# A change to a kernel

A Trainium2 kernel in Tile. Each change is traced through the code before it is run; then its result is given, and at the end why.

## The inputs

The reference program's inputs, by name, type and shape:

~~~text
x: float32 [8, 512, 256]
cond_1024: float32 [8, 256]
mask_BxS_bk1: bool [8, 512]
L0_cond_Wq: float32 [256, 256]
L0_cond_bq: float32 [256]
L0_cond_Wk: float32 [256, 256]
L0_cond_bk: float32 [256]
L0_cond_Wv: float32 [256, 256]
L0_cond_bv: float32 [256]
L0_cond_Wo: float32 [256, 256]
L0_cond_bo: float32 [256]
L0_cond_Wln1: float32 [256, 512]
L0_cond_bln1: float32 [512]
L0_cond_Wln2: float32 [256, 512]
L0_cond_bln2: float32 [512]
L0_cond_W1: float32 [256, 1024]
L0_cond_b1: float32 [1024]
L0_cond_W2: float32 [1024, 256]
L0_cond_b2: float32 [256]
L1_cond_W_mod: float32 [256, 1536]
L1_cond_b_mod: float32 [1536]
L1_cond_W_qkv: float32 [256, 3072]
L1_cond_W_out: float32 [1024, 256]
L1_cond_b_out: float32 [256]
L1_cond_W1: float32 [256, 1024]
L1_cond_b1: float32 [1024]
L1_cond_W2: float32 [1024, 256]
L1_cond_b2: float32 [256]
L2_cond_qkv_w: float32 [768, 256]
L2_cond_qkv_b: float32 [768]
L2_cond_proj_w: float32 [256, 256]
L2_cond_proj_b: float32 [256]
L2_cond_fc1_w: float32 [1024, 256]
L2_cond_fc1_b: float32 [1024]
L2_cond_fc2_w: float32 [256, 1024]
L2_cond_fc2_b: float32 [256]
L2_cond_ada_w: float32 [1536, 256]
L2_cond_ada_b: float32 [1536]
L3_cond_norm1_w: float32 [256]
L3_cond_norm1_b: float32 [256]
L3_cond_norm2_w: float32 [256]
L3_cond_norm2_b: float32 [256]
L3_cond_adaln1_W: float32 [256, 768]
L3_cond_adaln1_b: float32 [768]
L3_cond_adaln2_W: float32 [256, 768]
L3_cond_adaln2_b: float32 [768]
L3_cond_in_proj_W: float32 [256, 1024]
L3_cond_conv_w: float32 [512, 1, 4]
L3_cond_conv_b: float32 [512]
L3_cond_x_proj_W: float32 [512, 80]
L3_cond_dt_proj_W: float32 [16, 512]
L3_cond_dt_proj_b: float32 [512]
L3_cond_A_log: float32 [512, 32]
L3_cond_Dp: float32 [512]
L3_cond_out_proj_W: float32 [512, 256]
L3_cond_w1: float32 [256, 384]
L3_cond_w2: float32 [256, 384]
L3_cond_w3: float32 [384, 256]
~~~

## The kernel

This version passes the check below. Parts that the changes do not touch are left out, as marked.

~~~python
from contextlib import ExitStack
import concourse.bass as bass
import concourse.tile as tile
from concourse import mybir
from concourse._compat import with_exitstack
F32 = mybir.dt.float32
U8 = mybir.dt.uint8
AF = mybir.ActivationFunctionType
ALU = mybir.AluOpType
AX = mybir.AxisListType
PSUM = bass.MemoryType.PSUM
B, L, D = 8, 512, 256
N_STATE, D_IN, DT_RANK = 32, 512, 16
N_Q, N_G = D_IN // 32, N_STATE // 4
NEG = 1.0e9
# ... lines 16 to 21 stand in the diff
    ("bmod0", 8), ("bq0", 4), ("bk0", 4), ("bo0", 2), ("b10", 8), ("b20", 2),
    ("bmod1", 12), ("bo1", 2), ("b11", 8), ("b21", 2),
    ("bmod2", 12), ("bq2", 4), ("bk2", 4), ("bo2", 2), ("b12", 8), ("b22", 2),
    ("bmod3", 12), ("n1w", 2), ("n1b", 2), ("n2w", 2), ("n2b", 2),
    ("convw", 16), ("convb", 4), ("dtb", 4), ("Dp", 4),
]
VEC = {}
for _n, _k in _VECS:
    VEC[_n] = (sum(k for _, k in VEC.values()), _k)
N_VEC = sum(k for _, k in _VECS)
class Cfg:
    def __init__(self, layer, hd, pad, n_groups, eps, gelu, mods):
        self.layer, self.hd, self.pad, self.n_groups = layer, hd, pad, n_groups
        self.hpc = 128 // pad
        self.nh = 4 * self.hpc
        self.qscale = float(hd) ** -0.5
        self.eps, self.gelu = eps, gelu
        self.sh1, self.sc1, self.g1, self.sh2, self.sc2, self.g2 = mods
CFGS = [
    Cfg(0, 16, 32, 1, 1e-5, AF.Gelu, (2, 0, None, 6, 4, None)),
    Cfg(1, 64, 64, 2, 1e-5, AF.Gelu, (0, 2, 4, 6, 8, 10)),
    Cfg(2, 16, 32, 1, 1e-6, AF.Gelu_apprx_tanh, (0, 2, 4, 6, 8, 10)),
]
def run_interleaved(*gens):
# ... lines 46 to 59 stand in the diff
    cpool = ctx.enter_context(tc.tile_pool(name="cpool", bufs=1))
    base = cpool.tile([128, C_BASE], F32, tag="base", name="base")
    nc.sync.dma_start(base, t["cst"][:, 0:C_BASE])
    ident = base[:, C_ID : C_ID + 128]
    mean_w = base[:, C_MEAN : C_MEAN + 128]
    vec = cpool.tile([128, N_VEC], F32, tag="vec", name="vec")
    nc.sync.dma_start(vec, t["vec"])
    eps_t = {}
    for e in (1e-5, 1e-6):
        eps_t[e] = cpool.tile([128, 1], F32, tag=f"eps{e}", name="eps_t")
        nc.vector.memset(eps_t[e], e)
    def vcol(name, i):
        o, k = VEC[name]
        assert i < k
        return vec[:, o + i : o + i + 1]
    dram = ctx.enter_context(tc.tile_pool(name="dram", bufs=1, space=bass.MemoryType.DRAM))
    x_mid = {
        (l, b): dram.tile([D, L], F32, tag=f"xm{l}_{b}", name="x_mid") for l in range(3) for b in range(B)
    }
    modT = []
    for l, n in enumerate((8, 12, 12, 12)):
        modT.append(cpool.tile([128, n, B], F32, tag=f"mod{l}", name="modT"))
    cT = cpool.tile([128, 2, B], F32, tag="cT", name="cT")
    sT = cpool.tile([128, 2, B], F32, tag="sT", name="sT")
    sc3 = [cpool.tile([128, 2, B], F32, tag=f"sc3{i}", name="sc3") for i in range(2)]
    sh3 = [cpool.tile([128, 2, B], F32, tag=f"sh3{i}", name="sh3") for i in range(2)]
    def use_exp_ln(pin=True):
        with tc.high_priority():
# ... lines 88 to 118 stand in the diff
        apool = actx.enter_context(tc.tile_pool(name="apool", bufs=1))
        a2 = actx.enter_context(tc.tile_pool(name="a2", bufs=2))
        ps = actx.enter_context(tc.tile_pool(name="ps", bufs=1, space=PSUM))
        def bank():
            return ps.tile([128, L], F32, tag="s", name="s", bufs=7)
        nc.sync.dma_start(cT, t["cT"].rearrange("(k p) n -> p k n", p=128))
        nc.scalar.activation(sT, cT, AF.Silu)
        use_exp_ln()
        held = {"norm": False, "g": False}
        PASS, DONE = 0, 2
        def passes(n):
            for _ in range(n):
                yield PASS
        def modulation(l):
            n = modT[l].shape[1]
            src = cT if l == 0 else sT
            held["g"] = True
            w = apool.tile([128, 2, n * 128], F32, tag="g", name="wmod")
            for i in range(2):
                cs = slice(i * n * 64, (i + 1) * n * 64)
                (nc.sync if l else nc.scalar).dma_start(
                    w[:, :, cs], t[f"wmod{l}"][:, cs].rearrange("(k p) m -> p k m", p=128)
                )
            yield from passes(6)
            mp = bank()
            for m in range(n):
                for k in range(2):
                    nc.tensor.matmul(
                        mp[:, m * B : (m + 1) * B], w[:, k, m * 128 : (m + 1) * 128], src[:, k, :],
                        start=k == 0, stop=k == 1,
                    )
            held["g"] = False
            o = VEC[f"bmod{l}"][0]
            nc.vector.tensor_tensor(
                modT[l],
                mp[:, 0 : n * B].rearrange("p (m b) -> p m b", b=B),
                vec[:, o : o + n, None].to_broadcast([128, n, B]),
                ALU.add,
            )
            for c0 in (0, 4) if l == 0 else (2, 8):
                nc.vector.tensor_scalar(
                    modT[l][:, c0 : c0 + 2, :], modT[l][:, c0 : c0 + 2, :], 1.0, None, ALU.add
                )
            yield DONE
        def late_modulations():
            for l in range(1, 4):
                yield from modulation(l)
            for i, (w, bias, s0, h0) in enumerate((("n1w", "n1b", 2, 0), ("n2w", "n2b", 8, 6))):
                ow, ob = VEC[w][0], VEC[bias][0]
                bw = vec[:, ow : ow + 2, None].to_broadcast([128, 2, B])
                bb = vec[:, ob : ob + 2, None].to_broadcast([128, 2, B])
                s = modT[3][:, s0 : s0 + 2, :]
                nc.vector.tensor_tensor(sc3[i], s, bw, ALU.mult)
                nc.vector.tensor_tensor(sh3[i], s, bb, ALU.mult)
                nc.vector.tensor_tensor(sh3[i], sh3[i], modT[3][:, h0 : h0 + 2, :], ALU.add)
        x_of = {}
        def load_x(l, b):
            if (l, b) in x_of:
                return
            x = apool.tile([128, 2, L], F32, tag="x", name="x", bufs=5)
            src = x_mid[l - 1, b] if l else t["xT"][:, b * L : (b + 1) * L]
            nc.sync.dma_start(x, src.rearrange("(k p) n -> p k n", p=128))
# ... lines 181 to 184 left out
        def load_attn(cfg, g=0):
            l = cfg.layer
            src = t[f"wqkv{l}"].rearrange("(k p) m -> p k m", p=128)
            w = apool.tile([128, 2, 1536 if l == 1 else 768], F32, tag="wqkv", name="wqkv")
            if l == 1:
                for i in range(3):
                    o = i * 1024 + g * 512
                    nc.sync.dma_start(w[:, :, i * 512 : (i + 1) * 512], src[:, :, o : o + 512])
            else:
                for i in range(2):
                    pad = a2.tile([128, 2, L], F32, tag="p", name="pad", bufs=N_P)
                    nc.sync.dma_start(pad, src[:, :, i * 512 : (i + 1) * 512])
                    for k in range(2):
                        dst = w[:, k, i * 256 : (i + 1) * 256].rearrange("p (h r) -> p h r", r=16)
# ... lines 199 to 216 left out
                w = apool.tile(shape, F32, tag=tag, name="w_" + tag)
# ... lines 218 to 221 left out
        for _ in modulation(0):
# ... lines 223 to 227 left out
        for i, name in enumerate(("bq0", "bk0", "bq2", "bk2")):
            o = VEC[name][0]
            src = vec[:, o : o + 4].rearrange("p (k e) -> p e k", e=2)
            for e in range(2):
                nc.tensor.matmul(
                    bank0[64 * e : 64 * e + 64, 2 * i : 2 * i + 2], pick, src[:, e, :], start=True, stop=True,
                    tile_position=(0, 64 * e),
# ... lines 235 to 269 left out
        def rows(cfg, j):
            return slice(j * cfg.pad, (j + 1) * cfg.pad)
        class Dense:
# ... lines 273 to 276 left out
            def step(self, streams, i=0):
                while len(streams) > i:
                    r = next(streams[i], None)
                    if r is not None:
                        return r
                    streams.pop(i)
                return PASS
            def product(self, share=3):
                self.turn += 1
                late = self.turn % share
                n = PASS if late else self.step(self.preps)
                n = n or self.step(self.posts) or self.step(self.posts, 1)
                return n or (self.step(self.preps) if late else PASS)
# ... lines 290 to 299 left out
        dense = Dense()
        def normed(x, sc, sh, eps, tag):
            if tag == "b":
                yield from passes(2)
            xs = apool.tile([128, L], F32, tag="half" + tag, name="xs")
            nc.gpsimd.tensor_tensor(xs, x[:, 0, :], x[:, 1, :], ALU.add)
            yield from passes(2)
            mu = bank()
            nc.tensor.matmul(mu, mean_w, xs, start=True, stop=True)
            h = apool.tile([128, 2, L], F32, tag="h" + tag, name="h")
            sq = apool.tile([128, 2, L], F32, tag="sq", name="sq")
# ... lines 311 to 316 left out
            var = bank()
# ... lines 318 to 333 left out
        def prep(u):
            cfg, b, l = u.cfg, u.b, u.cfg.layer
            before = units[u.idx - 2] if u.idx > 1 else None
# ... lines 337 to 426 left out
        def attend_q(us):
# ... lines 428 to 440 left out
            def weights(u, it, ss):
# ... lines 442 to 444 left out
                sums = a2.tile([128, 2], F32, tag="sums", name="sums", bufs=4)
# ... lines 446 to 501 left out
        def attend_k(us):
            cfg = us[0].cfg
            steps = [(u, n) for u in us for n in range(16)]
# ... lines 505 to 575 left out
        def residual(cfg, b, m, p, bias, gate):
            x = x_of[cfg.layer, b][:, m, :]
            if gate is not None:
                gate = modT[cfg.layer][:, gate + m, b : b + 1]
# ... lines 580 to 588 left out
        def long_product(w, m, srcs, first=0):
# ... lines 590 to 596 left out
        def post(us):
            u = us[-1]
            cfg, b, l = u.cfg, u.b, u.cfg.layer
            while not u.weighed:
                yield PASS
            if u.b == 0 and l:
                load_out(cfg)
                yield from passes(4)
            wo, w1, w2 = W["wo"], W["w1"], W["w2"]
            if l != 1:
                yield from passes(2)
                p = bank()
                for qt in range(4):
                    nc.tensor.transpose(
                        p[:, qt * 16 : (qt + 1) * 16], u.s16[:, qt * 128 : (qt + 1) * 128], ident[0:16, 0:16]
# ... lines 612 to 615 left out
                nc.gpsimd.tensor_copy(wide, rec[:, :, None].to_broadcast([128, 64, 16]))
# ... lines 617 to 619 left out
                for k in range(2):
                    p = bank()
                    for qt in range(4):
                        nc.tensor.transpose(
                            p[:, qt * 128 : (qt + 1) * 128], wide[:, qt, k * 128 : (k + 1) * 128], ident
                        )
                    nc.vector.tensor_tensor(u.ot[k], u.ot[k], p, ALU.mult)
                    yield 1
                yield PASS
            srcs = [v.ot[c] for v in us for c in sorted(v.ot)]
# ... lines 630 to 633 left out
            mod = modT[l]
            while held["norm"]:
                yield PASS
            held["norm"] = True
            for h in normed(x_of[l, b], col(mod, cfg.sc2, b), col(mod, cfg.sh2, b), cfg.eps, "a"):
                if isinstance(h, int):
                    yield h
            while held["g"]:
                yield PASS
            held["g"] = True
            g = apool.tile([128, 8, L], F32, tag="g", name="g")
            for c in range(8):
                p = plain(w1, c * 128, h, 2)
                if c % 2:
                    nc.scalar.activation(g[:, c, :], p, AF.Identity, bias=vcol(f"b1{l}", c))
                else:
                    nc.vector.tensor_scalar(g[:, c, :], p, vcol(f"b1{l}", c), None, ALU.add)
                yield DONE
            yield PASS
            held["norm"] = False
            nc.scalar.activation(g, g, cfg.gelu)
            use_exp_ln(pin=False)
            dense.want += GELU
            yield from passes(2)
# ... lines 658 to 662 left out
            held["g"] = False
            nc.sync.dma_start(x_mid[l, b].rearrange("(k p) n -> p k n", p=128), x_of.pop((l, b)))
        with tc.manual_schedule(
            engines={
                nc.tensor.engine, nc.vector.engine, nc.scalar.engine, nc.gpsimd.engine, nc.sync.engine
            }
        ):
            dense.preps += [prep(u) for u in units]
            dense.prepared(units[0])
            dense.posts.append(late_modulations())
            for l, cfg in enumerate(CFGS):
                us = [u for u in units if u.cfg is cfg]
                dense.posts += [post(us[i : i + cfg.n_groups]) for i in range(0, len(us), cfg.n_groups)]
                (attend_q if l == 1 else attend_k)(us)
            while dense.posts:
# ... lines 678 to 699 stand in the diff
            nc.scalar.activation(
# ... lines 701 to 845 stand in the diff
        todo = []
        def run_due(turns):
            for i in range(len(todo)):
                todo[i][0] -= turns
            while todo and todo[0][0] <= 0:
                todo.pop(0)[1]()
# ... lines 852 to 972 stand in the diff
    a = {k: np.asarray(v) for k, v in i.items()}
    def pad_heads(w, axis, hd=16, pad=32):
        w = np.moveaxis(w, axis, 0)
        z = np.zeros((w.shape[0] // hd, pad) + w.shape[1:], w.dtype)
        z[:, :hd] = w.reshape((-1, hd) + w.shape[1:])
        return np.moveaxis(z.reshape((-1,) + w.shape[1:]), 0, axis)
    r = {}
    r["xT"] = a["x"].reshape(B * L, D).T
    r["cT"] = a["cond_1024"].T
    r["mask"] = a["mask_BxS_bk1"].reshape(1, B * L)
# ... lines 983 to 994 left out
    r["bv0"] = a["L0_cond_bv"].reshape(1, D)
    r["bv2"] = a["L2_cond_qkv_b"][512:768].reshape(1, D)
# ... lines 997 to 1002 left out
    r["w_in"] = a["L3_cond_in_proj_W"]
    wx = a["L3_cond_x_proj_W"]
    r["w_x"] = np.concatenate([wx[:, DT_RANK:], wx[:, :DT_RANK]], 1)
    r["w_dt"] = a["L3_cond_dt_proj_W"]
    r["A_log"] = a["L3_cond_A_log"]
    r["w_out"] = a["L3_cond_out_proj_W"]
    r["w_g1"], r["w_g2"], r["w_g3"] = a["L3_cond_w1"], a["L3_cond_w2"], a["L3_cond_w3"]
    def head_bias(v, row=None):
        z = pad_heads(v, 0).copy()
        if row is not None:
            z.reshape(16, 32)[:, row] = 1.0
        return z
    conv = a["L3_cond_conv_w"].reshape(4, 128, 4).transpose(1, 0, 2).reshape(128, 16)
    vecs = {
# ... lines 1017 to 1027 left out
        "convb": a["L3_cond_conv_b"], "dtb": a["L3_cond_dt_proj_b"], "Dp": a["L3_cond_Dp"],
    }
    vec = np.zeros((128, N_VEC), f)
    for name, (o, k) in VEC.items():
        vec[:, o : o + k] = conv if name == "convw" else vecs[name].reshape(k, 128).T
    r["vec"] = vec
    c = np.zeros((128, C_END), f)
    c[:, C_ID : C_ID + 128] = np.eye(128)
    c[:, C_MEAN : C_MEAN + 128] = 1.0 / D
# ... lines 1037 to 1044 left out
def kernel(**inputs):
    import numpy as _np
    import concourse.bacc as _bacc
    from concourse.bass_utils import run_bass_kernel_spmd as _run
    nc = _bacc.Bacc("TRN2", target_bir_lowering=False, num_devices=1)
    laid, arrays, args = _layout(inputs), {}, {}
# ... lines 1051 to 1061 left out
~~~

## The check

Each version is built for the chip and then run in the instruction-level simulator with its race detector on. The run must end, and the outputs must be finite and agree with the reference within bounds. A version can fail by a data race, a semaphore race, a deadlock, NaN or inf, wrong values, a read of memory that it has not written, or a refusal by the build. The simulator fills memory that was never written with NaN and refuses most reads of bytes that still belong to an earlier tile. Tile gives a tile its slot at its first write; tiles of one tag take their slots in the order in which the code first writes them, while other ready work may be reordered; a deadlock over slots is found when the kernel is built.

## Change 1, to the kernel above

~~~diff
--- before.py
+++ after.py
@@ -16,6 +16,8 @@
 LEAD, K_RATE, Q_RATE = 6, 3.7, 6.0
 GELU = 4.0
 N_P, N_OT = 4, 11
+N_U, N_DT, N_HS = 7, 5, 4
+SUMS_LATE, DIAG, STAGGER, RATE, CREDIT = 3, "AAAA", 2, 4.0, 4.0
 C_ID, C_MEAN, C_EM, C_E32, C_E64 = 0, 128, 256, 384, 896
 C_BASE, C_END = 256, 1408
 _VECS = [
@@ -46,14 +48,6 @@
     live = list(gens)
     while live:
         live = [g for g in live if next(g, "end") != "end"]
-def paced(gen, n, first=0):
-    yield from (None for _ in range(first))
-    turns = 0.0
-    for _ in gen:
-        turns += n
-        while turns >= 1.0:
-            turns -= 1.0
-            yield None
 @with_exitstack
 def dit_mamba_kernel(ctx: ExitStack, tc: tile.TileContext, t, out):
     nc = tc.nc
@@ -88,31 +82,6 @@
             load = nc.scalar.preload_act_table_set("natural_log_exp_and_others")
             if pin:
                 tc.keep_in_program_order(load)
-    def layernorm(x, sc, sh, eps, hpool, tmp, ps, sq_tag="sq", fine=False):
-        mu = ps()
-        for k in range(2):
-            nc.tensor.matmul(mu, mean_w, x[:, k, :], start=k == 0, stop=k == 1)
-        if fine:
-            yield None
-        h = hpool.tile([128, 2, L], F32, tag="h", name="h")
-        nc.vector.tensor_tensor(h, x, mu[:, None, :].to_broadcast([128, 2, L]), ALU.subtract)
-        yield None
-        sq = tmp.tile([128, 2, L], F32, tag=sq_tag, name="sq")
-        nc.scalar.activation(sq, h, AF.Square)
-        if fine:
-            yield None
-        var = ps()
-        for k in range(2):
-            nc.tensor.matmul(var, mean_w, sq[:, k, :], start=k == 0, stop=k == 1)
-        yield None
-        r = tmp.tile([128, L], F32, tag="rstd", name="rstd")
-        nc.scalar.activation(r, var, AF.Ln, bias=eps_t[eps])
-        nc.scalar.activation(r, r, AF.Exp, scale=-0.5)
-        yield None
-        nc.gpsimd.tensor_tensor(h, h, r[:, None, :].to_broadcast([128, 2, L]), ALU.mult)
-        for k in range(2):
-            nc.gpsimd.tensor_scalar(h[:, k, :], h[:, k, :], sc(k), sh(k), ALU.mult, ALU.add)
-        yield h
     def col(tile_, c0, b):
         return lambda k: tile_[:, c0 + k, b : b + 1]
     with ExitStack() as actx:
@@ -678,22 +647,39 @@
                 dense.product()
     with ExitStack() as mctx:
         mp_ = mctx.enter_context(tc.tile_pool(name="mp", bufs=1))
-        m2 = mctx.enter_context(tc.tile_pool(name="m2", bufs=2))
-        mh = mctx.enter_context(tc.tile_pool(name="mh", bufs=1))
         scr = mctx.enter_context(tc.tile_pool(name="scr", bufs=2, space=bass.MemoryType.DRAM))
         ps_m = mctx.enter_context(tc.tile_pool(name="ps_m", bufs=1, space=PSUM))
         def bank():
             return ps_m.tile([128, L], F32, tag="bank", name="bank")
-        def load(name, shape, tag):
-            w = mp_.tile(shape, F32, tag=tag, name="w_" + tag)
-            nc.sync.dma_start(w, t[name].rearrange("(k p) m -> p k m", p=128))
-            return w
-        w_in = load("w_in", [128, 2, 1024], "w_in")
-        w_x = load("w_x", [128, 4, 80], "w_x")
+        conv_s = [scr.tile([128, 8, 128], F32, tag=f"cv{i}", name="conv_s", bufs=1) for i in range(2)]
+        order = ["w_x0", "cv0", "cv1"]
+        for b in range(B):
+            order += ["cv0", "cv1", "w_z0"] + ["w_x0", "cv0", "cv1"] * (b + 1 < B)
+        ring = {}
+        def fetch(name, tag="wp", bufs=2):
+            w = mp_.tile([128, 1024], F32, tag=tag, name="w", bufs=bufs)
+            if name in ("w_x0", "w_z0"):
+                src, k = t["w_in"].rearrange("(k p) m -> p k m", p=128), 2
+                src = src[:, :, 0:D_IN] if name == "w_x0" else src[:, :, D_IN:]
+            elif name[:2] == "cv":
+                src, k = conv_s[int(name[2])], 8
+            else:
+                k = t[name].shape[0] // 128
+                src = t[name].rearrange("(k p) m -> p k m", p=128)
+            m = src.shape[-1]
+            ring[name] = w[:, 0 : k * m].rearrange("p (k m) -> p k m", k=k)
+            nc.sync.dma_start(ring[name], src)
+        def use(name):
+            assert order.pop(0) == name
+            if order:
+                fetch(order[0])
+            return ring[name]
+        w_x = mp_.tile([128, 4, 80], F32, tag="w_x", name="w_x")
+        nc.sync.dma_start(w_x, t["w_x"].rearrange("(k p) m -> p k m", p=128))
         w_dt = mp_.tile([80, D_IN], F32, tag="w_dt", name="w_dt")
         nc.sync.dma_start(w_dt[64:80, :], t["w_dt"])
         negA = mp_.tile([128, N_Q, N_G], F32, tag="negA", name="negA")
-        a_log = mh.tile([128, N_Q, N_STATE], F32, tag="e", name="a_log")
+        a_log = mp_.tile([128, N_Q, N_STATE], F32, tag="lg", name="a_log")
         for n in range(4):
             r = slice(32 * n, 32 * n + 32)
             nc.sync.dma_start(a_log[r, :, :], t["A_log"].rearrange("(q d) s -> d q s", d=32))
@@ -701,145 +687,251 @@
                 negA[r, :, :], a_log.rearrange("p q (g n) -> p q g n", n=4)[r, :, :, n], AF.Exp
             )
         nc.vector.tensor_scalar(negA, negA, -1.0, None, ALU.mult)
-        w_out = load("w_out", [128, 4, D], "w_out")
-        w_g1 = load("w_g1", [128, 2, 384], "w_g1")
-        w_g2 = load("w_g2", [128, 2, 384], "w_g2")
-        w_g3 = load("w_g3", [128, 3, D], "w_g3")
         r32 = mp_.tile([128, 32], F32, tag="r32", name="r32")
         nc.vector.tensor_reduce(r32, ident.rearrange("p (j d) -> p d j", d=32), AX.X, ALU.add)
-        r128 = mp_.tile([128, 4, 32], F32, tag="r128", name="r128")
-        nc.vector.tensor_copy(r128, r32[:, None, :].to_broadcast([128, 4, 32]))
-        r128 = r128.rearrange("p n d -> p (n d)")
-        conv_d = mp_.tile([128, 16, 128], F32, tag="conv_d", name="conv_d")
-        for i in range(16):
-            nc.vector.tensor_scalar(conv_d[:, i, :], ident, vcol("convw", i), None, ALU.mult)
+        eye = mp_.tile([128, 64], F32, tag="eye", name="eye")
+        nc.vector.tensor_tensor(eye, ident[:, 0:64], ident[:, 64:128], ALU.add)
+        for i in range(2):
+            w = mp_.tile([128, 8, 128], F32, tag="wp", name="conv_d", bufs=2)
+            for j in range(8):
+                nc.vector.tensor_scalar(w[:, j, :], ident, vcol("convw", 8 * i + j), None, ALU.mult)
+            nc.sync.dma_start(conv_s[i], w)
         dp_d = mp_.tile([128, 4, 128], F32, tag="dp_d", name="dp_d")
         for c in range(4):
             nc.vector.tensor_scalar(dp_d[:, c, :], ident, vcol("Dp", c), None, ALU.mult)
-        da_t = [ps_m.tile([128, 2, L], F32, tag=f"da{i}", name="da") for i in range(2)]
+        da_t = [mp_.tile([128, 2, L], F32, tag=f"da{i}", name="da") for i in range(3)]
         for da in da_t:
             nc.vector.memset(da[:, 1, 0:1], 0.0)
+        xp = mp_.tile([128, 4, L + 6], F32, tag="xp", name="xp")
+        nc.vector.memset(xp[:, :, 0:3], 0.0)
+        nc.vector.memset(xp[:, :, L + 3 : L + 6], 0.0)
+        fetch(order[0])
+        WAIT, LAST = -1, 100
         st = {}
-        def chunks(n, product, take):
-            for c in range(n):
-                p = product(c)
-                yield
-                take(c, p)
-                yield
-        def dense(w, src, n_k):
-            def product(c):
-                p = bank()
-                for k in range(n_k):
+        n_p = N_G // 2
+        n_k = N_Q * n_p
+        held = [False]
+        n_u = [0, 0]
+        def dense(w, src, n_k, c):
+            p = yield from free_bank()
+            for k in range(n_k):
+                if k == 2:
+                    yield 2
+                nc.tensor.matmul(
+                    p, w[:, k, c * 128 : (c + 1) * 128], src[:, k, :], start=k == 0, stop=k == n_k - 1
+                )
+            return p
+        def free_bank():
+            while held[0]:
+                yield WAIT
+            held[0] = True
+            return bank()
+        def taken():
+            held[0] = False
+        def load_x3(b, tag):
+            x = st[tag, b] = mp_.tile([128, 2, L], F32, tag=tag, name=tag)
+            nc.sync.dma_start(x, x_mid[2, b].rearrange("(k p) n -> p k n", p=128))
+        def norm3(x, h, sq, r, sc, sh):
+            mu = yield from free_bank()
+            for k in range(2):
+                nc.tensor.matmul(mu, mean_w, x[:, k, :], start=k == 0, stop=k == 1)
+            yield 2 + LAST
+            nc.vector.tensor_tensor(h, x, mu[:, None, :].to_broadcast([128, 2, L]), ALU.subtract)
+            taken()
+            yield LAST
+            nc.scalar.activation(sq, h, AF.Square)
+            yield LAST
+            var = yield from free_bank()
+            for k in range(2):
+                nc.tensor.matmul(var, mean_w, sq[:, k, :], start=k == 0, stop=k == 1)
+            nc.scalar.activation(r, var, AF.Ln, bias=eps_t[1e-5])
+            taken()
+            nc.scalar.activation(r, r, AF.Exp, scale=-0.5)
+            yield 2 + LAST
+            nc.gpsimd.tensor_tensor(h, h, r[:, None, :].to_broadcast([128, 2, L]), ALU.mult)
+            yield LAST
+            for k in range(2):
+                nc.scalar.activation(h[:, k, :], h[:, k, :], AF.Identity, bias=sh(k), scale=sc(k))
+            yield LAST
+        def gates(b):
+            h = st.pop(("hz", b))
+            zs = mp_.tile([128, 4, L], F32, tag="zs", name="zs")
+            st["zs", b] = zs
+            w = use("w_z0")
+            for c in range(4):
+                p = yield from dense(w, h, 2, c)
+                nc.scalar.copy(zs[:, c, :], p)
+                taken()
+                yield 2
+        def convolve(b, rev):
+            us = st["us"] = []
+            for c in range(4):
+                if c % 2 == 0:
+                    w = use(f"cv{c // 2}")
+                while n_u[0] - n_u[1] >= N_U:
+                    yield WAIT
+                n_u[0] += 1
+                p = yield from free_bank()
+                for k in range(4):
+                    if k == 2:
+                        yield 2
+                    o = 6 - k if rev else k
                     nc.tensor.matmul(
-                        p, w[:, k, c * 128 : (c + 1) * 128], src[:, k, :], start=k == 0, stop=k == n_k - 1
+                        p, w[:, (c % 2) * 4 + k, :], xp[:, c, o : o + L],
+                        start=k == 0, stop=k == 3,
                     )
-                return p
-            return product
+                us.append(mp_.tile([128, L], F32, tag="u", name="u", bufs=N_U))
+                nc.scalar.activation(us[c], p, AF.Identity, bias=vcol("convb", c))
+                taken()
+                yield 2
         def prep3(b, rev):
             if not rev:
-                x = mp_.tile([128, 2, L], F32, tag="x", name="x", bufs=2)
-                nc.sync.dma_start(x, x_mid[2, b].rearrange("(k p) n -> p k n", p=128))
-                st["x", b] = x
-                for h in layernorm(
-                    x, col(sc3[0], 0, b), col(sh3[0], 0, b), 1e-5, mh, mh, bank, "g3", fine=True
-                ):
-                    yield
-                xp = mp_.tile([128, 4, L + 6], F32, tag="xp", name="xp")
-                st["xp"] = xp
-                nc.gpsimd.memset(xp[:, :, 0:3], 0.0)
-                nc.gpsimd.memset(xp[:, :, L + 3 : L + 6], 0.0)
-                zs = m2.tile([128, 4, L], F32, tag="zs", name="zs")
-                st["zs", b] = zs
-                yield from chunks(
-                    8, dense(w_in, h, 2),
-                    lambda c, p: nc.scalar.copy(xp[:, c, 3 : L + 3] if c < 4 else zs[:, c - 4, :], p),
-                )
-            xp = st["xp"]
-            u = m2.tile([128, 4, L], F32, tag="u", name="u")
-            def conv(c):
-                p = bank()
-                for k in range(4):
-                    o = 6 - k if rev else k
-                    nc.tensor.matmul(
-                        p, conv_d[:, c * 4 + k, :], xp[:, c, o : o + L], start=k == 0, stop=k == 3
-                    )
-                return p
-            yield from chunks(
-                4, conv,
-                lambda c, p: nc.scalar.activation(u[:, c, :], p, AF.Identity, bias=vcol("convb", c)),
-            )
-            if not rev:
-                nc.scalar.activation(st["zs", b], st["zs", b], AF.Silu)
-            nc.scalar.activation(u, u, AF.Silu)
-            use_exp_ln()
-            yield
-            p = bank()
+                h = st["hz", b]
+                r = mp_.tile([128, L], F32, tag="uc", name="rstd")
+                yield from norm3(
+                    h, h, xp[:, 0:2, 3 : L + 3], r, col(sc3[0], 0, b), col(sh3[0], 0, b)
+                )
+                w = use("w_x0")
+                for c in range(4):
+                    p = yield from dense(w, h, 2, c)
+                    nc.scalar.copy(xp[:, c, 3 : L + 3], p)
+                    taken()
+                    yield 2
+                yield from convolve(b, rev)
+            us = st.pop("us")
+            if rev:
+                zs = st["zs", b]
+                nc.scalar.activation(zs, zs, AF.Silu)
+            for u in us:
+                nc.scalar.activation(u, u, AF.Silu)
+            use_exp_ln(pin=False)
+            yield LAST
+            p = yield from free_bank()
             for c in range(4):
-                nc.tensor.matmul(p[0:80, :], w_x[:, c, :], u[:, c, :], start=c == 0, stop=c == 3)
-            yield
-            bcd = m2.tile([80, L], F32, tag="bcd", name="bcd")
+                if c == 2:
+                    yield 2
+                nc.tensor.matmul(p[0:80, :], w_x[:, c, :], us[c], start=c == 0, stop=c == 3)
+            bcd = mp_.tile([80, L], F32, tag="bcd", name="bcd")
             nc.scalar.copy(bcd, p[0:80, :])
-            bc_s = scr.tile([64, L], F32, tag="bc", name="bc_s")
-            nc.sync.dma_start(bc_s, bcd[0:64, :])
-            yield
-            ud, dt_s, ud_s = [], [], []
-            def step(c):
-                p = bank()
+            taken()
+            c_s = scr.tile([32, L], F32, tag="cs", name="c_s")
+            nc.sync.dma_start(c_s, bcd[32:64, :])
+            yield 2 + LAST
+            p = yield from free_bank()
+            for s in range(4):
+                nc.tensor.transpose(
+                    p[:, 32 * s : 32 * s + 32], bcd[0:32, 128 * s : 128 * s + 128], ident[0:32, 0:32]
+                )
+            bs = mp_.tile([128, 4, 2, n_p, 4], F32, tag="bs", name="bs")
+            for s in range(4):
+                nc.scalar.copy(
+                    bs[:, s], p[:, 32 * s : 32 * s + 32].rearrange("p (g i n) -> p i g n", i=2, n=4)
+                )
+            taken()
+            b_s = scr.tile([L, 2, 4 * n_p], F32, tag="bs", name="b_s")
+            nc.sync.dma_start(b_s.rearrange("(s p) i n -> p s (i n)", p=128), bs.rearrange("p s i g n -> p s (i g n)"))
+            bt = mp_.tile([128, 8, 4 * n_p], F32, tag="bt", name="bt", bufs=2)
+            for i in range(2):
+                nc.sync.dma_start(
+                    bt[64 * i : 64 * i + 64, :, :], b_s[:, i, :].rearrange("(s p) n -> p s n", p=64)
+                )
+            yield 1
+            st["bt", b, rev] = bt
+            ut_s, dt_s = [], []
+            st["in", b, rev] = us, ut_s, dt_s, c_s
+            def steps_of(c):
+                p = yield from free_bank()
                 nc.tensor.matmul(
                     p, w_dt[64:80, c * 128 : (c + 1) * 128], bcd[64:80, :], start=True, stop=True
                 )
-                return p
-            p = step(0)
-            yield
-            for c in range(4):
-                e = mh.tile([128, L], F32, tag="e", name="e")
+                e = mp_.tile([128, L], F32, tag="e", name="e", bufs=2)
                 nc.scalar.activation(e, p, AF.Abs, bias=vcol("dtb", c))
-                pos = mh.tile([128, L], F32, tag="pos", name="pos")
-                nc.vector.tensor_scalar(pos, p, vcol("dtb", c), 0.0, ALU.add, ALU.max)
+                dt = mp_.tile([128, L], F32, tag="dt", name="dt", bufs=2)
+                nc.scalar.activation(dt, p, AF.Relu, bias=vcol("dtb", c))
+                taken()
                 nc.scalar.activation(e, e, AF.Exp, scale=-1.0)
-                yield
-                dt = m2.tile([128, L], F32, tag="dt", name="dt")
-                nc.scalar.activation(dt, e, AF.Ln, bias=1.0)
-                d = mh.tile([128, L], F32, tag="d", name="d")
-                nc.vector.tensor_scalar(d, e, 1.0, -1.0, ALU.add, ALU.add)
-                yield
-                nc.gpsimd.tensor_tensor(d, e, d, ALU.subtract)
-                nc.gpsimd.tensor_tensor(d, d, pos, ALU.add)
-                if c < 3:
-                    p = step(c + 1)
-                yield
-                nc.gpsimd.tensor_tensor(dt, dt, d, ALU.add)
-                uc = m2.tile([128, L], F32, tag="ud", name="ud", bufs=8)
-                nc.gpsimd.tensor_tensor(uc, u[:, c, :], dt, ALU.mult)
-                ud.append(uc)
-                for src, dst in ((dt, dt_s), (uc, ud_s)):
-                    dst.append(scr.tile([128, L], F32, tag="du", name="du_s", bufs=16))
-                    nc.sync.dma_start(dst[-1], src)
-                yield
-            st["in", b, rev] = u, ud, dt_s, ud_s, bc_s
-        def post3(b, xs):
+                lg = mp_.tile([128, L], F32, tag="lg", name="lg")
+                nc.scalar.activation(lg, e, AF.Ln, bias=1.0)
+                d = mp_.tile([128, L], F32, tag="d", name="d")
+                nc.scalar.activation(d, e, AF.Identity, bias=1.0)
+                yield 1
+                nc.gpsimd.tensor_tensor(dt, dt, lg, ALU.add)
+                nc.vector.scalar_tensor_tensor(e, d, -1.0, e, ALU.add, ALU.subtract)
+                yield 0
+                nc.vector.tensor_tensor(dt, dt, e, ALU.subtract)
+                dt_s.append(scr.tile([128, L], F32, tag="dt", name="dt_s", bufs=8))
+                nc.sync.dma_start(dt_s[-1], dt)
+                uc = mp_.tile([128, L], F32, tag="uc", name="uc")
+                nc.vector.tensor_tensor(uc, us[c], dt, ALU.mult)
+                yield 0
+                p = yield from free_bank()
+                for s in range(4):
+                    nc.tensor.transpose(
+                        p[:, 128 * s : 128 * s + 128], uc[:, 128 * s : 128 * s + 128], ident
+                    )
+                ut = mp_.tile([128, 4, 128], F32, tag="ut", name="ut")
+                nc.scalar.copy(ut.rearrange("p s d -> p (s d)"), p)
+                taken()
+                ut_s.append(scr.tile([L, 128], F32, tag="ut", name="ut_s", bufs=8))
+                nc.sync.dma_start(ut_s[-1].rearrange("(s p) d -> p s d", p=128), ut)
+                yield 1
+            live, c, i = [], 0, 0
+            while live or c < 4:
+                if i % STAGGER == 0 and c < 4:
+                    live.append(steps_of(c))
+                    c += 1
+                cost = 0
+                for g in list(live):
+                    n = next(g, None)
+                    while n == WAIT:
+                        yield WAIT
+                        n = next(g, None)
+                    if n is None:
+                        live.remove(g)
+                    cost += n or 0
+                i += 1
+                yield cost + LAST
+        def project(b, xs):
+            x = st["x", b]
+            for m in range(2):
+                p = yield from dense(ring["w_out"], xs, 4, m)
+                yield 2 + LAST
+                nc.vector.scalar_tensor_tensor(
+                    x[:, m, :], p, modT[3][:, 4 + m, b : b + 1], x[:, m, :], ALU.mult, ALU.add
+                )
+                taken()
+            projected.add(b)
+        def mlp3(b):
             x = st.pop(("x", b))
-            def add(gate):
-                def take(m, p):
-                    nc.vector.scalar_tensor_tensor(
-                        x[:, m, :], p, modT[3][:, gate + m, b : b + 1], x[:, m, :], ALU.mult, ALU.add
-                    )
-                return take
-            yield from chunks(2, dense(w_out, xs, 4), add(4))
-            for h in layernorm(
-                x, col(sc3[1], 0, b), col(sh3[1], 0, b), 1e-5, mh, mh, bank, "g3", fine=True
-            ):
-                yield
-            g = mh.tile([128, 3, L], F32, tag="g3", name="g3")
-            yield from chunks(3, dense(w_g1, h, 2), lambda c, p: nc.scalar.copy(g[:, c, :], p))
+            fetch("w_g1", "wq", 1)
+            h = mp_.tile([128, 2, L], F32, tag="h", name="h")
+            g = mp_.tile([128, 3, L], F32, tag="g3", name="g3")
+            yield from norm3(x, h, g[:, 0:2, :], g[:, 2, :], col(sc3[1], 0, b), col(sh3[1], 0, b))
+            for c in range(3):
+                p = yield from dense(ring["w_g1"], h, 2, c)
+                nc.scalar.copy(g[:, c, :], p)
+                taken()
+                yield 2
+            fetch("w_g2", "wq", 1)
             nc.scalar.activation(g, g, AF.Silu)
-            use_exp_ln()
-            yield
-            yield from chunks(
-                3, dense(w_g2, h, 2),
-                lambda c, p: nc.vector.tensor_tensor(g[:, c, :], g[:, c, :], p, ALU.mult),
-            )
-            yield from chunks(2, dense(w_g3, g, 3), add(10))
+            use_exp_ln(pin=False)
+            yield LAST
+            yield LAST
+            for c in range(3):
+                p = yield from dense(ring["w_g2"], h, 2, c)
+                yield 2 + LAST
+                nc.vector.tensor_tensor(g[:, c, :], g[:, c, :], p, ALU.mult)
+                taken()
+            fetch("w_g3", "wq", 1)
+            yield LAST
+            yield LAST
+            for m in range(2):
+                p = yield from dense(ring["w_g3"], g, 3, m)
+                yield 1 + LAST
+                nc.vector.scalar_tensor_tensor(
+                    x[:, m, :], p, modT[3][:, 10 + m, b : b + 1], x[:, m, :], ALU.mult, ALU.add
+                )
+                taken()
             nc.sync.dma_start(
                 out[:, b * L : (b + 1) * L].rearrange("(k p) n -> p k n", p=128), x
             )
@@ -852,121 +944,216 @@
         def later(turns, fn):
             todo.append([turns, fn])
             todo.sort(key=lambda e: e[0])
-        def recur(b, rev, ys):
-            u, ud, dt_s, ud_s, bc_s = st.pop(("in", b, rev))
-            def spread(q):
-                rep = []
-                for name, s in (("dtr", dt_s), ("ur", ud_s)):
-                    rt = mp_.tile([128, L], F32, tag=name, name=name, bufs=2 if name == "ur" else 3)
-                    src = s[q // 4][32 * (q % 4) : 32 * (q % 4) + 32, :]
+        dtr, cs, dg, uts = {}, {}, {}, {}
+        def spread(step, q):
+            if (step, q) in dtr:
+                return
+            dt_s = st[("in",) + step][2]
+            rt = mp_.tile([128, L], F32, tag="dtr", name="dtr", bufs=N_DT)
+            src = dt_s[q // 4][32 * (q % 4) : 32 * (q % 4) + 32, :]
+            for n in range(4):
+                nc.sync.dma_start(rt[32 * n : 32 * n + 32, :], src)
+            dtr[step, q] = rt
+        def spread_u(step, c):
+            if (step, c) in uts:
+                return
+            w = mp_.tile([128, 8, 128], F32, tag="uts", name="uts", bufs=2)
+            for i in range(2):
+                nc.sync.dma_start(
+                    w[64 * i : 64 * i + 64, :, :],
+                    st[("in",) + step][1][c].rearrange("(s p) d -> p s d", p=64),
+                )
+            uts[step, c] = w
+        def spread_c(step, gp):
+            w = mp_.tile([128, 2, L], F32, tag="cs", name="cs", bufs=n_p)
+            src = st[("in",) + step][3].rearrange("(g n) t -> n g t", n=4)
+            for n in range(4):
+                nc.sync.dma_start(
+                    w[32 * n : 32 * n + 32, :, :],
+                    src[n : n + 1, 2 * gp : 2 * gp + 2, :].to_broadcast([32, 2, L]),
+                )
+            cs[step, gp] = w
+        def diagonal(step, gp, s):
+            if s == 0:
+                dg[step, gp] = mp_.tile([128, 8, 4, 64], F32, tag="dg", name="dg", bufs=n_p)
+            o = dg[step, gp][:, 2 * s : 2 * s + 2]
+            bt = st[("bt",) + step][:, 2 * s : 2 * s + 2, 4 * gp : 4 * gp + 4]
+            if DIAG[s] == "A":
+                for i in range(2):
                     for n in range(4):
-                        nc.sync.dma_start(rt[32 * n : 32 * n + 32, :], src)
-                    rep.append(rt)
-                return rep
-            reps = [spread(0)]
-            bs, cs = [], []
-            src = bc_s.rearrange("(i g n) t -> i n g t", i=2, n=4)
-            for gp in range(N_G // 2):
-                for i, dst in ((0, bs), (1, cs)):
-                    w = mp_.tile([128, 2, L], F32, tag=f"bc{i}", name="bc", bufs=4)
-                    for n in range(4):
-                        nc.sync.dma_start(
-                            w[32 * n : 32 * n + 32, :, :],
-                            src[i, n : n + 1, 2 * gp : 2 * gp + 2, :].to_broadcast([32, 2, L]),
-                        )
-                    dst.append(w)
-            reps.append(spread(1))
+                        nc.scalar.activation(o[:, i, n, :], eye, AF.Copy, scale=bt[:, i, n : n + 1])
+            else:
+                (nc.vector if DIAG[s] == "V" else nc.gpsimd).tensor_tensor(
+                    o, eye[:, None, None, :].to_broadcast([128, 2, 4, 64]),
+                    bt[:, :, :, None].to_broadcast([128, 2, 4, 64]), ALU.mult,
+                )
+        n_pairs, done, projected, credit = [0], set(), set(), [0.0]
+        def recur(step, nxt, ys):
+            b, rev = step
+            us = st[("in",) + step][0]
+            for q in range(4):
+                spread(step, q)
+            spread_u(step, 0)
             def flat(a):
                 a = a.rearrange("p g t -> p (g t)")
                 return a[:, ::-1] if rev else a
-            n_p = N_G // 2
-            n_k = N_Q * n_p
-            hs, yc, up = {}, {}, {}
-            def rows(q):
-                return slice(32 * (q % 4), 32 * (q % 4) + 32)
-            def on_pool(k):
-                return k % n_p == 2 and k // n_p % 4 != 3
-            def widen(q):
-                up[q] = ps_m.tile([128, L], F32, tag="up", name="up", bufs=2)
-                nc.tensor.matmul(up[q], r128[rows(q), :], ud[q // 4][rows(q), :], start=True, stop=True)
-            def inputs(k):
-                q, gp = divmod(k, n_p)
-                hs[k] = mp_.tile([128, 2, L], F32, tag="hs", name="hs", bufs=7)
-                if on_pool(k):
+            hs, yc, bx, da_of = {}, {}, {}, {}
+            def fill(k):
+                c, gp, j = k // 16, k % 16 // 4, k % 4
+                bx[k] = ps_m.tile([128, 2, L], F32, tag="bx", name="bx", bufs=3)
+                d = dg[step, gp]
+                for s in range(8):
+                    for n in range(4):
+                        for i in range(2):
+                            nc.tensor.matmul(
+                                bx[k][32 * n : 32 * n + 32, i, 64 * s : 64 * s + 64],
+                                uts[step, c][64 * i : 64 * i + 64, s, 32 * j : 32 * j + 32],
+                                d[64 * i : 64 * i + 64, s, n, :],
+                                start=True, stop=True, tile_position=(64 * i, 32 * n),
+                            )
+            def decay(k):
+                c, gp, j = k // 16, k % 16 // 4, k % 4
+                da = da_of[k] = da_t[n_pairs[0] % 3]
+                n_pairs[0] += 1
+                for i in range(2):
+                    o = slice(1, L) if i == 1 and not rev else slice(0, L - 1) if i == 0 and rev else slice(0, L)
+                    g = 2 * gp + i
+                    nc.scalar.activation(
+                        da[:, i, o], dtr[step, 4 * c + j][:, o], AF.Exp, scale=negA[:, 4 * c + j, g : g + 1]
+                    )
+            def scan(k):
+                t_, j = divmod(k, 2)
+                if j == 0:
+                    hs[t_] = mp_.tile([128, 2, 2, L], F32, tag="hs", name="hs", bufs=N_HS)
+                h = flat(hs[t_][:, j])
+                da = da_of.pop(k)
+                nc.vector.tensor_tensor_scan(h, flat(da), flat(bx.pop(k)), 0.0, ALU.mult, ALU.add)
+                if k >= n_k - 3:
+                    nc.vector.memset(da[:, 1, 0:1] if rev else da[:, 0, L - 1 : L], 0.0)
+                if j:
                     nc.gpsimd.tensor_tensor(
-                        hs[k], bs[gp], reps[q][1][:, None, :].to_broadcast([128, 2, L]), ALU.mult
+                        hs[t_], hs[t_],
+                        cs[step, k % 16 // 4][:, None, :, :].to_broadcast([128, 2, 2, L]), ALU.mult,
                     )
-                else:
-                    nc.vector.tensor_tensor(hs[k], bs[gp], up[q][:, None, :].to_broadcast([128, 2, L]), ALU.mult)
-            def scan(k):
-                da = da_t[k % 2]
-                nc.vector.tensor_tensor_scan(flat(hs[k]), flat(da), flat(hs[k]), 0.0, ALU.mult, ALU.add)
-                if k >= n_k - 2:
-                    nc.vector.memset(da[:, 1, 0:1] if rev else da[:, 0, L - 1 : L], 0.0)
-                nc.gpsimd.tensor_tensor(hs[k], hs[k], cs[k % n_p], ALU.mult)
             def take(c):
+                assert rev or b == 0 or b - 1 in projected
                 if rev:
                     nc.vector.tensor_tensor(ys[:, c, :], st["zs", b][:, c, :], yc[c], ALU.mult)
                 else:
                     nc.scalar.copy(ys[:, c, :], yc[c])
-            def sums(k):
-                q, gp = divmod(k, n_p)
-                c = q // 4
-                if q % 4 == 0 and gp == 0:
+            def sums(c, gp):
+                credit[0] -= 2
+                if gp == 0:
+                    credit[0] -= 1 + rev
+                    n_u[1] += 1
                     yc[c] = ps_m.tile([128, L], F32, tag="yc", name="yc")
-                    nc.tensor.matmul(yc[c], dp_d[:, c, :], u[:, c, :], start=True, stop=False)
+                    nc.tensor.matmul(yc[c], dp_d[:, c, :], us[c], start=True, stop=False)
                     if rev:
                         nc.tensor.matmul(yc[c], ident, ys[:, c, :], start=False, stop=False)
-                r = rows(q)
-                h = hs.pop(k)
+                t_ = (16 * c + 4 * gp) // 2
+                h = [hs.pop(t_), hs.pop(t_ + 1)]
                 for i in range(2):
-                    nc.tensor.matmul(
-                        yc[c][r, :], r32, h[:, i, :], start=False, stop=gp == n_p - 1 and i == 1,
-                        tile_position=(0, r.start),
-                    )
-                if q % 4 == 3 and gp == n_p - 1:
-                    later(1, lambda: take(c))
+                    for j in range(4):
+                        nc.tensor.matmul(
+                            yc[c][32 * j : 32 * j + 32, :], r32, h[j // 2][:, j % 2, i, :],
+                            start=False, stop=gp == n_p - 1 and i == 1, tile_position=(0, 32 * j),
+                        )
+                if gp == n_p - 1:
+                    later(2, lambda: take(c))
+                    if c == 3:
+                        later(2, lambda: done.add(step))
             for k in range(n_k):
-                q, gp = divmod(k, n_p)
-                if gp == 0:
-                    if q + 2 < N_Q:
-                        reps.append(spread(q + 2))
-                if k == 0:
-                    widen(0)
-                if gp == 1 and q + 1 < N_Q:
-                    widen(q + 1)
-                da = da_t[k % 2]
-                for i in range(2):
-                    o = slice(1, L) if i == 1 and not rev else slice(0, L - 1) if i == 0 and rev else slice(0, L)
-                    g = 2 * gp + i
-                    nc.scalar.activation(da[:, i, o], reps[q][0][:, o], AF.Exp, scale=negA[:, q, g : g + 1])
-                if k not in hs:
-                    inputs(k)
-                if k + 2 < n_k and on_pool(k + 2):
-                    inputs(k + 2)
+                c, gp, j = k // 16, k % 16 // 4, k % 4
                 run_due(1)
-                later(1, lambda k=k: scan(k))
-                later(3, lambda k=k: sums(k))
-                yield
+                if k % 2 == 0:
+                    fill(k)
+                    fill(k + 1)
+                    decay(k)
+                    decay(k + 1)
+                later(2, lambda k=k: scan(k))
+                if j == 3:
+                    later(2 + SUMS_LATE, lambda c=c, gp=gp: sums(c, gp))
+                    if c == 3 and nxt:
+                        for s in range(4):
+                            later(1 + s, lambda gp=gp, s=s: diagonal(nxt, gp, s))
+                        later(4, lambda gp=gp: spread_c(nxt, gp))
+                if c < 3:
+                    if k % 16 in (6, 13, 14, 15):
+                        spread(step, 4 * (c + 1) + (6, 13, 14, 15).index(k % 16))
+                    if k % 16 == 2:
+                        spread_u(step, c + 1)
+                elif k % 16 == 13 and nxt and ("in",) + nxt in st and len(st[("in",) + nxt][2]) > 0:
+                    spread(nxt, 0)
+                    if st[("in",) + nxt][1]:
+                        spread_u(nxt, 0)
+                yield k
         mctx.enter_context(
             tc.manual_schedule(
-                engines={nc.tensor.engine, nc.vector.engine, nc.scalar.engine, nc.gpsimd.engine}
+                engines={
+                    nc.tensor.engine, nc.vector.engine, nc.scalar.engine, nc.gpsimd.engine, nc.sync.engine
+                }
             )
         )
         steps = [(b, rev) for b in range(B) for rev in (False, True)]
+        def before(step):
+            b, rev = step
+            if rev:
+                conv = convolve(b, True)
+                if b:
+                    for _ in range(6):
+                        yield next(conv)
+                    while (b - 1, True) not in done:
+                        yield WAIT
+                yield from conv
+                yield from gates(b)
+                if b + 1 < B:
+                    load_x3(b + 1, "hz")
+            yield from prep3(b, rev)
+        def behind(b, ys):
+            while (b, True) not in done:
+                yield WAIT
+            yield from project(b, ys)
+            yield from mlp3(b)
+            if b + 1 < B:
+                load_x3(b + 1, "x")
+                fetch("w_out", "wq", 1)
+        load_x3(0, "hz")
         run_interleaved(prep3(*steps[0]))
-        after = iter(())
-        for i, (b, rev) in enumerate(steps):
-            if not rev:
-                ys = mp_.tile([128, 4, L], F32, tag="ys", name="ys")
-            streams = [recur(b, rev, ys), paced(after, 1.8, 6)]
-            if i + 1 < len(steps):
-                streams.append(paced(prep3(*steps[i + 1]), 2.0 if steps[i + 1][1] else 1.2))
-            run_interleaved(*streams)
-            after = post3(b, ys) if rev else iter(())
+        for gp in range(n_p):
+            spread_c(steps[0], gp)
+            for s in range(4):
+                diagonal(steps[0], gp, s)
+        ys = mp_.tile([128, 4, L], F32, tag="ys", name="ys")
+        load_x3(0, "x")
+        fetch("w_out", "wq", 1)
+        post = iter(())
+        for i, step in enumerate(steps):
+            b, rev = step
+            nxt = steps[i + 1] if i + 1 < len(steps) else None
+            prep = before(nxt) if nxt else iter(())
+            if b and not rev:
+                for _ in post:
+                    pass
+                post = behind(b - 1, ys)
+            for k in recur(step, nxt, ys):
+                if k % 2 == 0:
+                    credit[0] = min(credit[0] + RATE, CREDIT)
+                    first = b and not rev and b - 1 not in projected
+                    for stream in (post, prep) if first else (prep, post):
+                        for _ in range(2):
+                            cost = next(stream, WAIT) if credit[0] > 0 else WAIT
+                            if cost == WAIT:
+                                break
+                            credit[0] -= cost % LAST
+                            if cost >= LAST:
+                                break
+            for _ in prep:
+                pass
+        for _ in post:
+            pass
         while todo:
             run_due(1)
-        run_interleaved(after)
+        run_interleaved(behind(B - 1, ys))
 def _layout(i):
     import numpy as np
     f = np.float32
~~~

### Trace

1. Hunks in order.
- Constants: adds N_U=7, N_DT=5, N_HS=4, SUMS_LATE=3, DIAG="AAAA", STAGGER, RATE, CREDIT.
- Removes `paced` and `layernorm`.
- Mamba setup: pools m2 and mh go. Weights stream through tag "wp" (2 slots) and "wq" (1 slot). `conv_s` goes to DRAM. `da_t` moves from PSUM to SBUF (3 tiles). `xp` and `ys` become single tiles. Adds `eye`, `free_bank`/`taken`, `norm3`, `gates`, `convolve`, `steps_of`, `project`, `mlp3`.
- Recurrence: adds `spread`, `spread_u`, `spread_c`, `diagonal`, and `fill` with row and column tiled matmuls into "bx". `sums` works per (c, gp). The sync engine joins the manual schedule. A new credit-paced driver.

2. PSUM: bank 1 + yc 1 + bx 3×2 = 8 banks, which fits. In `fill`, row tile i (`64 * i`) writes `bx[k][..., i, ...]`. Each i is 512 fp32, its own 2 KiB bank. The Trainium skill, PSUM page, forbids different row tiles in one bank at once; here the two row tiles use different banks. Each matmul is start and stop on its own 64 columns, so nothing accumulates.

3. SBUF, KiB per partition. wp 8, wq 4, lg 2, da 12, dp_d 2, hz 4, x 4, zs 8, u 14, uc 2, bcd 2, bt 1, e 4, dt 4, d 2, ut 2, h 4, g3 6, dtr 10, uts 8, cs 16, dg 32, hs 32, ys 8 = 191 KiB = 195584 B.
- Added bytes: xp 8288, w_x 1280, w_dt 2048, negA 512, r32 128, eye 256, bs 256, giving 208352.
- cpool: base 1024; vec 196 columns = 784, padded 800; eps 64; modT 256+3×384 = 1408; cT, sT, sc3, sh3 384. Sum 3680.
- Total 212032 B against about 212,800 B. It fits by about 800 B. With padding to 128 B (xp +32, vec +96, eps +192, six small tiles +384) it is 212736, still inside.

4. Weight ring. Does the traced use follow `order`? prep3(0,F): w_x0, cv0, cv1. before(0,T): cv0, cv1, w_z0. before(1,F): w_x0, cv0, cv1. This matches. `use(name)` fetches the next name while returning the current; two names in a row always differ (cv1 then cv0), so `ring[name]` is not overwritten. The new fetch takes the slot of the previous weight, whose matmuls are all traced.

5. Scan boundaries. Forward: flat index L is `da[:,1,0]`; it is zeroed at setup and `decay` writes `slice(1, L)`. Reverse: the boundary is `da[:,0,L-1]`, zeroed by `if k >= n_k - 3` for k=61,62,63, which covers all three tiles.
- `later(2, scan)` runs scan(k) in `run_due` of trip k+2. At trip 2: scan(0), then decay(2) into da2 and decay(3) into da0. At trip 4: scan(1) and scan(2) are done; decay(4) takes da1, decay(5) takes da2. Each overwrite follows its scan.
- Step change: scan(62) runs at new trip 0 before decay(0) (tile of 61) and decay(1) (tile of 62). Scan(63) runs at trip 1; its tile is reused at trip 2. Each memset precedes reuse.
- "bx" has 3 slots and follows the same pattern: fill(3) needs the slot of bx0, released by scan(0) traced in the same trip.

6. `hs`, 4 slots. sums(c,gp) runs at trip k+5 with k=3: trip 8. hs[4] is first written by scan(8) at trip 10, after sums released hs0 and hs1. hs[5] at trip 12 takes hs1's slot; hs[6] at 14 follows sums at 12.

7. `dg` and `cs`. diagonal(nxt,gp,0) at trip 52+4gp reuses dg[step,gp], last read by fill at trip 50+4gp. spread_c at 55+4gp; the last reader is the Pool multiply in scan(51+4gp) at trip 53+4gp. For gp=3 they land at new trips 0 to 3; first use is at trip 12. Both need `st["bt"]` at trip 52 and `st["in"]` at 55, else a KeyError at build.

8. Does prep reach `st["bt"]` by trip 52? At most two yields per even trip, credit at most 4, and sums subtract 2 every four trips (plus 1+rev every 16).
- before(b,T): convolve 8 yields, gates 4, then Silu, two for x-proj, one for bt; cost 16+8+0+4+1 = 29. Convolve of chunk 3 waits for n_u: 4+3=7, freed by sums(0,0) at trip 8. For b=0 this ends near trip 24.
- For b>0, post shares credit: project costs 8, mlp3 about 4+6+6+6 = 22, and steps_of 2×4. Income over 26 even trips is up to 104, less about 30 for sums. Prep has priority once projected. Enough.
- before(b,F): norm3 6 yields, dense 4, convolve 8, 4 more: 22 yields, cost 33, about trip 34. steps_of then needs about 11 rounds, near trip 58; any remainder is drained after the loop. `spread(nxt,0)` at trip 61 is guarded.

9. Could a drain loop spin at build on WAIT? `for _ in prep` spins if post holds the bank. Post holds it across a yield in project and mlp3. Post starts when done is set (sums(3,3) at trip 4, done at trip 6) and has about 27 yields; if unfinished it is not advanced in the reverse step only if replaced, but `post` persists and is still advanced there. A spin needs prep unfinished at trip 63 with post mid-hold; the budget of step 8 has prep ending earlier. Inside steps_of, a sibling never holds the bank across a yield: `taken()` precedes each yield.

10. `assert ... b - 1 in projected`: take(0) forward at trip 15+5+2 = 22; project runs first from trip 6 and needs about 5 yields. It holds. zs: gates(b) comes after `done`, which follows take(3) of the previous reverse step (stable sort), so the single slot is free.

11. Tags "lg", "d", "uc", "e", "dt" with staggered steps_of. c0 writes lg and d at round 0 and reads them at round 1; c1 starts at round 2. uc of c0 is written at round 2, read at round 3; c1 writes uc at round 4. No overlap. rstd on "uc" is read in norm3 before any steps_of. dtr: q0..3 live, q4 at trip 6 in slot 5; q5 at trip 13 reuses q0, last read by decay(12); q6 at 14 reuses q1 (decay(13) traced at trip 12); q7 at 15 reuses q2 (decay(14)). In the next chunk q8 at 22 reuses q3. The ring is consistent.

12. Values. fill: out[32n+d, t] = Σ_p uts[p,s,d]·eye[p,t']·bt[p,s,4gp+n] with half i holding state g=2gp+i, from `(g i n) -> i g n`. That matches negA's (g n) with partition 32n+d. Softplus: relu + lg − ((d−1) − e), equal to the old form. xp used as sq scratch is overwritten only after `var`; pads are untouched. xp is rewritten by norm3(b+1) after convolve(b,T) was traced. The two-SBUF-input ops all start at partition 0. Activation Copy with a pointer scale appears in no printed line of the passing code; the Trainium skill does not say it is refused.

13. No fault is shown. The riskiest new access is the row-tiled write in `fill`, closed by the index `i` of `bx[k][..., i, ...]` selecting separate banks. The remaining risks are the narrow SBUF margin, a builder refusal, and slot deadlock under the manually ordered sync queue. The forecast is a pass.

Verdict before the run: it passes the check (chance of passing: 66 in 100).

### Result

The version passed the check. It also gave the right result on a Trainium2 chip.

## Why change 1 passed

A near version failed with a data race:

~~~text
PsumBankConflict: PSUM bank conflict (core 0): PE WRITE(bx_23958) and the earlier PE WRITE(bx_23958) both use PSUM bank 1, partitions 0-31, and nothing orders them: the earlier instruction is PE instruction #10001 and engine PE is only synchronized with PE instructions through #9976. PSUM collision: two Tensor Engine matmuls from different row tiles (stationary operands at SBUF partitions 0 and 64, tiling mode 64x32) write the same PSUM bank quadrant (partitions 0-31 and 0-31) without ordering. The PE array runs different row tiles of one tiling mode concurrently; on trn2 this is NRT error 1004 (PSUM_COLLISION) at 4 or more fp32 columns per matmul and silently wrong sums at 1-2 columns.
[cut]
~~~

From that version to this one (the hunks that bear on the fault; 6 others are left out):

~~~diff
--- before.py
+++ after.py
@@ -823,11 +823,21 @@
                     p[:, 32 * s : 32 * s + 32], bcd[0:32, 128 * s : 128 * s + 128], ident[0:32, 0:32]
                 )
-            bt = mp_.tile([128, 4, 8 * n_p], F32, tag="bt", name="bt", bufs=2)
-            nc.scalar.copy(bt.rearrange("p s n -> p (s n)"), p[:, 0:128])
+            bs = mp_.tile([128, 4, 2, n_p, 4], F32, tag="bs", name="bs")
+            for s in range(4):
+                nc.scalar.copy(
+                    bs[:, s], p[:, 32 * s : 32 * s + 32].rearrange("p (g i n) -> p i g n", i=2, n=4)
+                )
             taken()
+            b_s = scr.tile([L, 2, 4 * n_p], F32, tag="bs", name="b_s")
+            nc.sync.dma_start(b_s.rearrange("(s p) i n -> p s (i n)", p=128), bs.rearrange("p s i g n -> p s (i g n)"))
+            bt = mp_.tile([128, 8, 4 * n_p], F32, tag="bt", name="bt", bufs=2)
+            for i in range(2):
+                nc.sync.dma_start(
+                    bt[64 * i : 64 * i + 64, :, :], b_s[:, i, :].rearrange("(s p) n -> p s n", p=64)
+                )
             yield 1
             st["bt", b, rev] = bt
-            uts, dt_s = [], []
-            st["in", b, rev] = us, uts, dt_s, c_s
+            ut_s, dt_s = [], []
+            st["in", b, rev] = us, ut_s, dt_s, c_s
             def steps_of(c):
                 p = yield from free_bank()
@@ -937,5 +945,5 @@
             todo.append([turns, fn])
             todo.sort(key=lambda e: e[0])
-        dtr, cs, dg = {}, {}, {}
+        dtr, cs, dg, uts = {}, {}, {}, {}
         def spread(step, q):
             if (step, q) in dtr:
@@ -947,4 +955,14 @@
                 nc.sync.dma_start(rt[32 * n : 32 * n + 32, :], src)
             dtr[step, q] = rt
+        def spread_u(step, c):
+            if (step, c) in uts:
+                return
+            w = mp_.tile([128, 8, 128], F32, tag="uts", name="uts", bufs=2)
+            for i in range(2):
+                nc.sync.dma_start(
+                    w[64 * i : 64 * i + 64, :, :],
+                    st[("in",) + step][1][c].rearrange("(s p) d -> p s d", p=64),
+                )
+            uts[step, c] = w
         def spread_c(step, gp):
             w = mp_.tile([128, 2, L], F32, tag="cs", name="cs", bufs=n_p)
@@ -958,23 +976,23 @@
         def diagonal(step, gp, s):
             if s == 0:
-                dg[step, gp] = mp_.tile([128, 4, 8, 64], F32, tag="dg", name="dg", bufs=n_p)
-            bt = st[("bt",) + step]
-            o = dg[step, gp][:, s]
+                dg[step, gp] = mp_.tile([128, 8, 4, 64], F32, tag="dg", name="dg", bufs=n_p)
+            o = dg[step, gp][:, 2 * s : 2 * s + 2]
+            bt = st[("bt",) + step][:, 2 * s : 2 * s + 2, 4 * gp : 4 * gp + 4]
             if DIAG[s] == "A":
-                for i in range(8):
-                    nc.scalar.activation(
-                        o[:, i, :], eye, AF.Copy, scale=bt[:, s, 8 * gp + i : 8 * gp + i + 1]
-                    )
+                for i in range(2):
+                    for n in range(4):
+                        nc.scalar.activation(o[:, i, n, :], eye, AF.Copy, scale=bt[:, i, n : n + 1])
             else:
                 (nc.vector if DIAG[s] == "V" else nc.gpsimd).tensor_tensor(
-                    o, eye[:, None, :].to_broadcast([128, 8, 64]),
-                    bt[:, s, 8 * gp : 8 * gp + 8, None].to_broadcast([128, 8, 64]), ALU.mult,
+                    o, eye[:, None, None, :].to_broadcast([128, 2, 4, 64]),
+                    bt[:, :, :, None].to_broadcast([128, 2, 4, 64]), ALU.mult,
                 )
         n_pairs, done, projected, credit = [0], set(), set(), [0.0]
         def recur(step, nxt, ys):
             b, rev = step
-            us, uts = st[("in",) + step][:2]
+            us = st[("in",) + step][0]
             for q in range(4):
                 spread(step, q)
+            spread_u(step, 0)
             def flat(a):
                 a = a.rearrange("p g t -> p (g t)")
@@ -985,16 +1003,13 @@
                 bx[k] = ps_m.tile([128, 2, L], F32, tag="bx", name="bx", bufs=3)
                 d = dg[step, gp]
-                for turn in range(2):
-                    for s in range(4):
-                        for n in range(4):
-                            for r in (turn, 1 - turn):
-                                i = (r + turn) % 2
-                                o = 128 * s + 64 * r
-                                nc.tensor.matmul(
-                                    bx[k][32 * n : 32 * n + 32, i, o : o + 64],
-                                    uts[c][64 * r : 64 * r + 64, s, 32 * j : 32 * j + 32],
-                                    d[64 * r : 64 * r + 64, s, 4 * i + n, :],
-                                    start=True, stop=True, tile_position=(64 * r, 32 * n),
-                                )
+                for s in range(8):
+                    for n in range(4):
+                        for i in range(2):
+                            nc.tensor.matmul(
+                                bx[k][32 * n : 32 * n + 32, i, 64 * s : 64 * s + 64],
+                                uts[step, c][64 * i : 64 * i + 64, s, 32 * j : 32 * j + 32],
+                                d[64 * i : 64 * i + 64, s, n, :],
+                                start=True, stop=True, tile_position=(64 * i, 32 * n),
+                            )
             def decay(k):
                 c, gp, j = k // 16, k % 16 // 4, k % 4
~~~

The place most likely to break is the row-tiled matmul in `fill`. The rule is in the Trainium skill, "PSUM — Partial Sum Buffer": matmuls of different row tiles of one tiling mode may run at once and must not share a bank and quadrant unless ordered. The message states the same rule. Program order on the Tensor engine does not separate them.

Here one index selects both. `tile_position=(64 * i, 32 * n)` names the row tile, and `bx[k][32 * n : 32 * n + 32, i, 64 * s : 64 * s + 64]` picks the half of `bx`. A half is 512 fp32, one 2 KiB bank, so each row tile keeps its own bank.

The near version took the row tile from `r` and the bank from `i = (r + turn) % 2`. In turn 0, r=0 wrote half 0. In turn 1, r=1 gave i=0 and wrote half 0 again, with no wait between the turns. Half 1 was crossed the same way, by r=1 in turn 0 and r=0 in turn 1. The message names such a pair: `bx_23958`, stationary operands at partitions 0 and 64, output partitions 0-31 (n=0).

The operand layout allows the pairing. `spread_u` loads the same rows into both partition halves of `uts`, and `bt[64 * i : 64 * i + 64, :, :]` receives `b_s[:, i, :]`. The chip run also gave the right result.

The trace in hindsight. The forecast was right, and step 2 decided it: each row tile in `fill` writes its own bank.

- Step 7, "last read by fill at trip 50+4gp" is right, and "spread_c at 55+4gp" gives gp=3 at new trip 3 and `diagonal` at trips 0 to 3, as stated.
- Step 8, "steps_of 2×4" is right: each `steps_of` yields 1+0+0+1, plus no other cost, so 2×4=8 holds; its trip estimates were rough.
- Step 8, "norm3 6 yields" is right: it has 6, namely `yield 2 + LAST`, `LAST`, `LAST`, `2 + LAST`, `LAST`, `LAST`, which confirms it.

Step 3 has two false counts. `bs` is `[128, 4, 2, n_p, 4]` with `n_p` = 4, so it takes 512 B and not 256. The `_VECS` entries sum to 132 columns and not 196, so `vec` takes 528 B, 544 padded, and cpool sums to 3424 B and not 3680. The two errors of 256 B cancel, so the total of 212032 B stands. Step 9's "about 27 yields" for post recounts to 24, 4 in `project` and 20 in `mlp3`; its argument does not depend on that number. Step 3 also guessed the padding; step 12 left Copy with a pointer scale open. The pass settles space, refusal and slot deadlock.

To carry over. When a change adds matmuls with different row values in `tile_position`, list for every loop trip the row tile, the PSUM bank and the output quadrant, and check that no bank and quadrant is written by two row tiles of one tiling mode without a wait or an explicit drain, across outer trips as well as inner ones.
